# Rescheduling the first LSTM step's state work and the LSTM weight transposes in the graph-convolution pipeline

A Trainium2 kernel in raw Bass, reviewed for correctness before it was run.

## The reference

~~~python
import numpy as np
import jax
import jax.numpy as jnp
def _softmax(x, axis=-1):
    return jax.nn.softmax(x, axis=axis)
def _gelu(x):
    return jax.nn.gelu(x, approximate=True)
def _silu(x):
    return jax.nn.silu(x)
def _sigmoid(x):
    return jax.nn.sigmoid(x)
def _layernorm(x, axis=-1, eps=1e-05):
    m = jnp.mean(x, axis=axis, keepdims=True)
    v = jnp.var(x, axis=axis, keepdims=True)
    return (x - m) / jnp.sqrt(v + eps)
def _scatter_add(tgt, idx, src, axis=0):
    return tgt.at[idx].add(src)
def _segment_sum(src, seg, n):
    return jax.ops.segment_sum(src, seg, n)
kernel_name = 'mk_adj_resnorm_d2_adj_r2_3860de'
def setup_inputs(seed: int=0):
    np.random.seed(seed)
    _w = jnp.asarray
    def _rec_inputs():
        import jax
        import jax.numpy as jnp
        _gk = jax.random.key(seed)
        x = -0.000125 + 0.9999 * jax.random.normal(jax.random.fold_in(_gk, 1), (64, 128, 128), jnp.float32)
        _w = (1.0 + jnp.arange(128, dtype=jnp.float32)) ** (-0.5)
        _w = _w / _w.mean()
        _pij = jnp.clip(0.015625 * _w[:, None] * _w[None, :], 0.0, 1.0)
        _a = jax.random.uniform(jax.random.fold_in(_gk, 2), (128, 128)) < _pij
        _a = jnp.logical_or(_a, jnp.swapaxes(_a, -1, -2))
        _a = jnp.logical_or(_a, jnp.eye(128, dtype=bool))
        _af = _a.astype(jnp.float32)
        _af = _af * jax.random.uniform(jax.random.fold_in(_gk, 3), (128, 128), jnp.float32, 0.05, 0.000488281)
        adj = _af
        return (x, adj)
    x, adj = _rec_inputs()
    def _L0_gnn_setup():
        import jax, jax.numpy as jnp
        import numpy as np
        B, T, D, H = (64, 1024, 128, 128)
        MAX_SKIP = 4
        def _lstm_last(Wih, Whh, bih, bhh, xs):
            N, _, Hd = xs.shape
            bias = bih + bhh
            def step(carry, x_t):
                h, c = carry
                g = x_t @ Wih.T + h @ Whh.T + bias
                i, f, gg, o = jnp.split(g, 4, axis=-1)
                c = jax.nn.sigmoid(f) * c + jax.nn.sigmoid(i) * jnp.tanh(gg)
                h = jax.nn.sigmoid(o) * jnp.tanh(c)
                return ((h, c), None)
            init = (jnp.zeros((N, Hd), xs.dtype), jnp.zeros((N, Hd), xs.dtype))
            (h_last, _), _ = jax.lax.scan(step, init, jnp.swapaxes(xs, 0, 1))
            return h_last
        key = jax.random.key(seed)
        ks = jax.random.split(key, 8)
        s = 0.05
        x = jax.random.normal(ks[0], (B, T, D), jnp.float32)
        adj = jax.random.uniform(ks[1], (T, T), jnp.float32) / T
        Wg0 = jax.random.normal(ks[2], (D, H), jnp.float32) * s
        bg0 = jnp.zeros((H,), jnp.float32)
        Wg1 = jax.random.normal(ks[3], (H, H), jnp.float32) * s
        bg1 = jnp.zeros((H,), jnp.float32)
        Wih = jax.random.normal(ks[4], (MAX_SKIP, 4 * H, H), jnp.float32) * s
        Whh = jax.random.normal(ks[5], (MAX_SKIP, 4 * H, H), jnp.float32) * s
        bih = jax.random.normal(ks[6], (MAX_SKIP, 4 * H), jnp.float32) * s
        bhh = jax.random.normal(ks[7], (MAX_SKIP, 4 * H), jnp.float32) * s
        return dict(x=x, adj=adj, Wg0=Wg0, bg0=bg0, Wg1=Wg1, bg1=bg1, Wih=Wih, Whh=Whh, bih=bih, bhh=bhh)
    _L0_gnn_all = _L0_gnn_setup()
    _L0_gnn_in = {k: v for k, v in _L0_gnn_all.items() if k in ('Wg0', 'bg0', 'Wg1', 'bg1', 'Wih', 'Whh', 'bih', 'bhh')}
    del _L0_gnn_all
    def _L1_gnn_setup():
        import jax, jax.numpy as jnp
        import numpy as np
        B, N, IN_DIM, OUT_DIM, H = (2, 2048, 128, 128, 4)
        HEAD_DIM = OUT_DIM // H
        EDGE_P = 0.01
        key = jax.random.key(seed)
        k1, k2, k3 = jax.random.split(key, 3)
        h = jax.random.normal(k1, (B, N, IN_DIM), dtype=jnp.float32)
        W = jax.random.normal(k2, (IN_DIM, 3 * OUT_DIM), dtype=jnp.float32) / np.sqrt(IN_DIM)
        adj = (jax.random.uniform(k3, (N, N)) < EDGE_P).astype(jnp.float32)
        adj = jnp.maximum(adj, jnp.eye(N, dtype=jnp.float32))
        return {'h': h, 'W': W, 'adj': adj}
    _L1_gnn_all = _L1_gnn_setup()
    _L1_gnn_in = {k: v for k, v in _L1_gnn_all.items() if k in ('W',)}
    del _L1_gnn_all
    return {'x': x, 'adj': adj, 'L0_gnn_Wg0': _L0_gnn_in['Wg0'], 'L0_gnn_bg0': _L0_gnn_in['bg0'], 'L0_gnn_Wg1': _L0_gnn_in['Wg1'], 'L0_gnn_bg1': _L0_gnn_in['bg1'], 'L0_gnn_Wih': _L0_gnn_in['Wih'], 'L0_gnn_Whh': _L0_gnn_in['Whh'], 'L0_gnn_bih': _L0_gnn_in['bih'], 'L0_gnn_bhh': _L0_gnn_in['bhh'], 'L1_gnn_W': _L1_gnn_in['W']}
def reference(x, adj, L0_gnn_Wg0, L0_gnn_bg0, L0_gnn_Wg1, L0_gnn_bg1, L0_gnn_Wih, L0_gnn_Whh, L0_gnn_bih, L0_gnn_bhh, L1_gnn_W):
    import jax
    import jax.numpy as jnp
    def _L0_gnn_ref(x, adj, Wg0, bg0, Wg1, bg1, Wih, Whh, bih, bhh):
        import jax, jax.numpy as jnp
        import numpy as np
        B, T, D, H = (64, 1024, 128, 128)
        MAX_SKIP = 4
        def _lstm_last(Wih, Whh, bih, bhh, xs):
            N, _, Hd = xs.shape
            bias = bih + bhh
            def step(carry, x_t):
                h, c = carry
                g = x_t @ Wih.T + h @ Whh.T + bias
                i, f, gg, o = jnp.split(g, 4, axis=-1)
                c = jax.nn.sigmoid(f) * c + jax.nn.sigmoid(i) * jnp.tanh(gg)
                h = jax.nn.sigmoid(o) * jnp.tanh(c)
                return ((h, c), None)
            init = (jnp.zeros((N, Hd), xs.dtype), jnp.zeros((N, Hd), xs.dtype))
            (h_last, _), _ = jax.lax.scan(step, init, jnp.swapaxes(xs, 0, 1))
            return h_last
        h = jax.nn.relu(jnp.einsum('ts,bsh->bth', adj, x @ Wg0 + bg0))
        h = jax.nn.relu(jnp.einsum('ts,bsh->bth', adj, h @ Wg1 + bg1))
        Bv, Tv, Hd = h.shape
        for p in range(1, MAX_SKIP + 1):
            nw = Tv // p
            wins = h[:, :nw * p, :].reshape(Bv * nw, p, Hd)
            last = _lstm_last(Wih[p - 1], Whh[p - 1], bih[p - 1], bhh[p - 1], wins)
            idx = jnp.arange(nw) * p + (p - 1)
            h = h.at[:, idx, :].set(last.reshape(Bv, nw, Hd))
        return h
    def _L1_gnn_ref(h, W, adj):
        import jax, jax.numpy as jnp
        import numpy as np
        B, N, IN_DIM, OUT_DIM, H = (2, 2048, 128, 128, 4)
        HEAD_DIM = OUT_DIM // H
        EDGE_P = 0.01
        Bn, Nn, _ = h.shape
        qkv = h @ W
        qkv = qkv.reshape(Bn, Nn, 3, H, HEAD_DIM).transpose(2, 0, 3, 1, 4)
        q, k, v = (qkv[0], qkv[1], qkv[2])
        mask = jnp.where(adj == 0, -jnp.inf, 0.0)
        scores = jnp.einsum('bhid,bhjd->bhij', q, k) / np.sqrt(HEAD_DIM) + mask
        attn = jax.nn.softmax(scores, axis=-1)
        out = jnp.einsum('bhij,bhjd->bhid', attn, v)
        return out.transpose(0, 2, 1, 3).reshape(Bn, Nn, OUT_DIM)
    x = _layernorm(x + _L0_gnn_ref(x, adj, L0_gnn_Wg0, L0_gnn_bg0, L0_gnn_Wg1, L0_gnn_bg1, L0_gnn_Wih, L0_gnn_Whh, L0_gnn_bih, L0_gnn_bhh), axis=-1)
    x = _layernorm(x + _L1_gnn_ref(x, L1_gnn_W, adj), axis=-1)
    return x
_drawn_inputs = setup_inputs
def setup_inputs(seed=0):
    import zlib
    import numpy as np
    out = dict(_drawn_inputs(seed))
    spreads = {'L0_gnn_bg0': (0.0, 0.8), 'L0_gnn_bg1': (0.0, 0.8)}
    factors = {'L0_gnn_Wg0': 8.0, 'L0_gnn_Wg1': 8.0, 'L0_gnn_Wih': 8.0, 'L0_gnn_Whh': 8.0}
    for name, (base, spread) in spreads.items():
        noise = np.random.default_rng([zlib.crc32(name.encode()), seed]).standard_normal(out[name].shape)
        drawn = base * np.exp(spread * noise) if base else spread * noise
        out[name] = jnp.asarray(drawn.astype(out[name].dtype))
    for name, factor in factors.items():
        out[name] = (out[name] * factor).astype(out[name].dtype)
    return out
~~~

## The kernel before

This version passed the check below.

Parts that the change does not touch are left out, as marked.

~~~python
from contextlib import ExitStack
import concourse.bass as bass
from concourse import mybir
class Turn:
    def __init__(self, number, register=None, stride=0):
        self.number, self.register, self.stride = number, register, stride
    def times(self, per, plus=0):
        fixed = self.number * per + plus
        return fixed if self.register is None else self.register * (self.stride * per) + fixed
    def ring(self, size, later=0):
        return (self.number + later) % size
def turns(engine, first, loop_from, loop_to, last, unroll):
    for n in range(first, loop_from):
        yield Turn(n)
    with engine.Fori(0, (loop_to - loop_from + 1) // unroll) as i:
        for u in range(unroll):
            yield Turn(loop_from + u, i, unroll)
    for n in range(loop_to + 1, last + 1):
        yield Turn(n)
class Step:
    def __init__(self, p, k, stream, start, done, forgets):
        self.p, self.k, self.stream, self.start, self.done, self.forgets = p, k, stream, start, done, forgets
        self.first, self.last = k == 0, k == p - 1
def gnn_lstm_attention(nc, x, adj, Wg0, bg0, Wg1, bg1, Wih, Whh, bih, bhh, Wqkv, out):
    F32, F32R = mybir.dt.float32, mybir.dt.float32r
    ALU, ACT, AX_X = mybir.AluOpType, mybir.ActivationFunctionType, mybir.AxisListType.X
    B, T, D = x.shape
    SKIPS = Wih.shape[0]
    HEADS, HD = 4, D // 4
    EPS = 1e-5
    MASKED = -3e38
    GB = 4
    GC = GB * T
    NG = B // GB
    BANK = 512
    GATE_I, GATE_F, GATE_G, GATE_O = range(4)
    FIRST_STEP = (GATE_I, GATE_G, GATE_O)
    LATER_STEP = (GATE_F, GATE_I, GATE_G, GATE_O)
    VW = 64
    TILE_GRAPHS = {1: 4, 2: 8, 3: 8, 4: 16}
    WINDOWS = {p: T // p for p in TILE_GRAPHS}
    COLS = {p: TILE_GRAPHS[p] * WINDOWS[p] for p in TILE_GRAPHS}
    PAIRS = {p: B // (2 * TILE_GRAPHS[p]) for p in TILE_GRAPHS}
# ... lines 44 to 48 left out
    ALL_STEPS = total
    PAIR_GROUPS = 2 * TILE_GRAPHS[SKIPS] // GB
    WEIGHT_LOADS = 7
    SPARE = 4
# ... lines 53 to 55 left out
    with ctx:
        def sb(name, shape, dt=F32):
            return ctx.enter_context(nc.sbuf_tensor(name, shape, dt))
        def sem(name):
            return ctx.enter_context(nc.semaphore(name))
# ... lines 61 to 64 left out
        bank = ctx.enter_context(nc.psum_tensor("bank", [128, 8, BANK], F32))
# ... lines 66 to 127 left out
        LAST_SHARE = range(GB - 1, GB)
        AX, H0, U, H1 = range(4)
        GATES_AT = 4
        TRANSPOSES, K_AND_V, Q, SCORES, PROB_T, WEIGHED = 0, 1, 2, 3, 5, 6
# ... lines 132 to 148 left out
        h0_made = counter("h0_made")
        h0_biased = counter("h0_biased")
        h0_out = counter("h0_out")
        u_made = counter("u_made")
        u_out = counter("u_out")
        h1_made = counter("h1_made")
        h1_out = counter("h1_out")
# ... lines 156 to 159 left out
        term_made = counter("term_made")
        cell_made = counter("cell_made")
        tanh_made = counter("tanh_made")
        state_made = counter("state_made")
        state_hi_made = counter("state_hi_made")
        state_lo_made = counter("state_lo_made")
        ones_made = sem("ones_made")
        res_in = sem("res_in")
        hsum_made = counter("hsum_made")
        ht_made = counter("ht_made")
        resid_made = counter("resid_made")
        bn_made = [counter(f"bn_made_{norm}") for norm in "12"]
        mom_made = [counter(f"mom_made_{norm}") for norm in "12"]
        eps_made = [counter(f"eps_made_{norm}") for norm in "12"]
        rstd_made = [counter(f"rstd_made_{norm}") for norm in "12"]
        shift_made = [counter(f"shift_made_{norm}") for norm in "12"]
        x1_made = counter("x1_made")
        x1t_made = counter("x1t_made")
        x1t_out = counter("x1t_out")
        k_made = counter("k_made")
        k_spread = counter("k_spread")
        q_made = counter("q_made")
        q_out = counter("q_out")
        v_made = counter("v_made")
        v_out = counter("v_out")
        scores_made = counter("scores_made")
        masked_made = counter("masked_made")
        max_made = counter("max_made")
        prob_made = counter("prob_made")
        probt_made = counter("probt_made")
        probt_out = counter("probt_out")
        weighed_made = counter("weighed_made")
        rec_made = counter("rec_made")
        attended_made = counter("attended_made")
        y_made = counter("y_made")
        out_made = counter("out_made")
        last_out = sem("last_out")
        stored = [counter(f"stored_{n}") for n in "012"]
        def graph_turns(engine):
            return turns(engine, 0, 4, NG - 1, NG + 3, 2)
        def attention_turns(engine):
            return turns(engine, 0, 2, NG - 3, NG + 1, 3)
        def exists(turn, back=0):
            return 0 <= turn.number - back < NG
        def slot_exists(g, b, back):
            return 0 <= g.number * GB + b - back < B
        def ring_back(g, b, back):
            n = g.number * GB + b - back
            return (n // GB) % 3, n % GB
        def seq_cols(seq, s):
            p = s.p
            tile = seq[:, bass.ds(s.start, TILE_GRAPHS[p] * T)]
            if p == 1:
                return tile
            if T % p == 0:
                return tile.rearrange("d (w p) -> d w p", p=p)[:, :, s.k]
            return tile.rearrange("d (b t) -> d b t", t=T)[:, :, s.k:s.k + p * (WINDOWS[p] - 1) + 1:p]
        def shaped(ap, p):
            ap = ap[:, 0:COLS[p]]
            return ap if T % p == 0 else ap.rearrange("d (b w) -> d b w", w=WINDOWS[p])
        def first_lstm_step(g):
            return Step(1, 0, g.ring(2), g.times(GC, -4 * GC), g.times(1, -3), None)
        def step_of(p, pair, k, stream):
            width = TILE_GRAPHS[p] * T
            return Step(p, k, stream, pair.times(2 * width, stream * width),
                        pair.times(2 * p, STEPS_BEFORE[p] + 2 * k + stream + 1),
                        pair.times(2 * (p - 1), FORGETS_BEFORE[p] + 2 * (k - 1) + stream + 1))
        def step_before(s, pair):
            if s.stream == 1:
                return step_of(s.p, pair, s.k, 0)
            if not s.first:
                return step_of(s.p, pair, s.k - 1, 1)
            if pair.number > 0:
                return step_of(s.p, Turn(pair.number - 1, pair.register, pair.stride), s.p - 1, 1)
            return step_of(s.p - 1, Turn(PAIRS[s.p - 1] - 1), s.p - 2, 1) if s.p > 2 else None
        def lstm_pairs(engine, p):
            yield Turn(0)
            with engine.Fori(0, PAIRS[p] - 1) as i:
                yield Turn(1, i, 1)
        SLOTS_AFTER = {0: [0], 2: [1], 3: [2, 3], 5: [4], 6: [5, 6, 7]}
        PE_SLOTS_AFTER = {**SLOTS_AFTER, 6: [5, 6], 7: [7]}
        POOL_SLOTS_AFTER = {0: [0], 2: [1], 3: [2, 3, 4], 6: [5, 6, 7, 8]}
        def lstm_phase(engine, lstm_step, attention_slot, slots_after=SLOTS_AFTER):
            for p in range(2, SKIPS):
                for pair in lstm_pairs(engine, p):
                    for k in range(p):
                        for stream in (0, 1):
                            lstm_step(step_of(p, pair, k, stream), pair)
            for pair in (Turn(0), Turn(1)):
                for k in range(SKIPS):
                    for stream in (0, 1):
                        lstm_step(step_of(SKIPS, pair, k, stream), pair)
                        if pair.number == 1:
                            for slot in slots_after.get(2 * k + stream, []):
                                attention_slot(Turn(slot // GB - 2), slot % GB)
        def transfers(turn, later=0):
            return turn.times(8, 8 * later + 16 - 8 * turn.ring(2, later))
        def stores_before(turn):
            stores = 16 * ((turn.number - 2) // 3)
            return stores if turn.register is None else turn.register * (16 * turn.stride // 3) + stores
        WT = [("ih", 0)] + [(kind, p) for p in range(1, SKIPS) for kind in ("ih", "hh")]
        WT_TURN = {2: (None, 0), NG: (1, 2), NG + 1: (3, 4), NG + 2: (5, 6)}
        WT_BANK = (4, AX, AX, AX, H0, AX, H0)
        def weights_now(turn, late_in_turn):
            n = WT_TURN.get(turn.number, (None, None))[late_in_turn]
            return [] if n is None else [n]
        def matrix_at(n):
            kind, p = WT[n]
            return 4 * (p if kind == "ih" else SKIPS + p - 1)
        def lstm_weights(kind, p):
            return (wih_hi[:, p], wih_lo[:, p]) if kind == "ih" else (whh_hi[:, p - 1], whh_lo[:, p - 1])
        def alone(engine):
            engine.sem_inc(carrier, 1)
        def by_head(ap):
            return ap.rearrange("p (h c) -> p h c", h=HEADS)
        def by_graph(ap):
            return ap.rearrange("p (b c) -> p b c", b=GB)
        def of(n, width=T):
            return slice(n * width, (n + 1) * width)
        block = ctx.enter_context(nc.Block())
        @block.sync
        def _(sp):
            sp.dma_start(adj_nat[:], adj).then_inc(adj_in, 16)
            def load_x(g):
                sp.wait_ge(ax_made, seen(g.times(1, -1)))
                sp.dma_start(by_graph(x_tile[:, g.ring(2)]),
                             x[bass.ds(g.times(GB), GB)].rearrange("b t d -> t b d")).then_inc(x_in[g.ring(2)], 16)
            sp.dma_start(by_graph(x_tile[:, 0]), x[0:GB].rearrange("b t d -> t b d")).then_inc(x_in[0], 16)
            sp.dma_start(by_graph(x_tile[:, 1]), x[GB:2 * GB].rearrange("b t d -> t b d")).then_inc(x_in[1], 16)
            sp.dma_start(w0[:], Wg0).then_inc(weights_in, 16)
            sp.dma_start(b0_rows[:], bg0.rearrange("(o d) -> o d", o=1).broadcast_to([128, D])).then_inc(weights_in, 16)
            load_x(Turn(2))
            sp.dma_start(w_nat[:, 0:BANK].rearrange("k (g d) -> k g d", d=D),
                         Wih[0].rearrange("(g k) d -> k g d", g=4)).then_inc(first_lstm_in, 16)
            load_x(Turn(3))
            sp.dma_start(w_nat[:, BANK:4 * BANK].rearrange("k (n d) -> k n d", d=D),
                         Wih[1:SKIPS].rearrange("p (g k) d -> k (p g) d", g=4)).then_inc(lstm_in, 16)
            sp.dma_start(w_nat[:, 4 * BANK:7 * BANK].rearrange("k (n d) -> k n d", d=D),
                         Whh[1:SKIPS].rearrange("p (g k) d -> k (p g) d", g=4)).then_inc(lstm_in, 16)
            for g in turns(sp, 4, 4, NG - 1, NG - 1, 2):
                load_x(g)
            sp.wait_ge(h1_lo, seen(NG))
            for g in turns(sp, -2, 2, NG - 3, NG + 1, 3):
                if exists(g, -2):
                    sp.wait_ge(resid_made, seen(g.times(1, 2)))
                    sp.dma_start(by_graph(x_res), x[bass.ds(g.times(GB, 2 * GB), GB)].rearrange("b t d -> t b d")).then_inc(res_in, 16)
                if exists(g, 2):
                    sp.wait_ge(out_made, seen(g.times(1, -1)))
                    if g.number >= NG:
                        sp.wait_ge(last_out, g.number + 1 - NG)
                    sp.dma_start(out[bass.ds(g.times(GB, -2 * GB), GB)].rearrange("b t d -> t b d"),
                                 by_graph(out_tile[:, g.ring(3, -2)])).then_inc(stored[g.ring(3, -2)], 16)
            for n in range(3):
                sp.wait_ge(stored[n], seen(16 * len(range(n, NG, 3))))
        @block.gpsimd
        def _(pool):
            nc.gpsimd.memset(ident[:], 1.0).then_inc(consts_made, 1)
            pool.wait_ge(consts_made, 1)
            nc.gpsimd.affine_select(out=ident[:], in_=ident[:], compare_op=ALU.is_equal, fill=0.0, base=0,
                                    pattern=[[-1, 128]], channel_multiplier=1).then_inc(consts_made, 1)
            for s in counters:
                pool.sem_inc(s, SPARE)
            nc.gpsimd.memset(eps[:], EPS)
            nc.gpsimd.memset(minus_half[:], -0.5)
            def lstm_step(s, pair=None):
                pool.wait_ge(state_hi_made, seen(s.done))
                alone(pool)
# ... lines 327 to 341 left out
            for g in graph_turns(pool):
                for n in weights_now(g, 0):
                    weights_lo(n)
                if exists(g, 3):
                    pool.wait_ge(h1_hi, seen(g.times(1, -2)))
                    alone(pool)
                    cols = bass.ds(g.times(GC, -3 * GC), GC)
                    nc.gpsimd.tensor_tensor(seq_lo[:, cols], h1[:, g.ring(2, -3)],
                                            seq_hi[:, cols].bitcast(F32), ALU.subtract).then_inc(h1_lo, 1)
                for n in weights_now(g, 1):
                    weights_lo(n)
                if exists(g, 4):
                    lstm_step(first_lstm_step(g))
            def inverse_deviation(norm, count):
                pool.wait_ge(mom_made[norm], seen(count))
# ... lines 357 to 364 left out
            def attention_slot(g, b):
                if b == 0 and exists(g, -2):
                    if g.number == -2:
                        pool.wait_ge(state_lo_made, seen(STEPS_BEFORE[SKIPS] + 2 * SKIPS))
                    elif g.number == PAIR_GROUPS - 2:
                        pool.wait_ge(state_lo_made, seen(ALL_STEPS))
                    pool.wait_ge(ht_made, seen(g.times(1, 2)))
                    alone(pool)
                    cols = bass.ds(g.times(GC, 2 * GC), GC)
                    nc.gpsimd.tensor_tensor(h_sum, seq_hi[:, cols].bitcast(F32),
                                            seq_lo[:, cols].bitcast(F32), ALU.add).then_inc(hsum_made, 1)
# ... lines 376 to 384 left out
                if b == 2 and exists(g, 2):
# ... lines 386 to 388 left out
                    normalize(1, out_tile[:, g.ring(3, -2)], y[:, g.ring(3, -2)], out_made,
                              LAST_SHARE if g.number >= NG else range(GB))
                if b == 3 and exists(g, -2):
                    pool.wait_ge(shift_made[0], seen(g.times(1, 3)))
# ... lines 393 to 402 left out
        def _(act):
# ... lines 404 to 414 left out
            def tanh_of_cell(s):
                act.wait_ge(cell_made, seen(s.done))
                nc.scalar.activation(tanh_cell[:, s.stream, 0:COLS[s.p]], cell[:, s.stream, 0:COLS[s.p]],
                                     ACT.Tanh, scale=0.5).then_inc(tanh_made, 1)
            def activate_gates(s, before=None):
                if before and not s.first:
                    tanh_of_cell(before)
# ... lines 422 to 427 left out
            def halve_weights(n):
                act.wait_ge(wt_made, n + 1)
                act.wait_ge(wt_lo, seen(n - 1))
                nc.scalar.activation(w_half[:, n % 2], bank[:, WT_BANK[n]], ACT.Copy, scale=0.5).then_inc(wt_half, 1)
            for g in graph_turns(act):
                for n in weights_now(g, 0):
                    halve_weights(n)
                if exists(g):
                    act.wait_ge(ax_made, seen(g.times(1, 1)))
                    act.wait_ge(h0_made, seen(g.times(1, -1)))
                    nc.scalar.activation(ax_sb[:, g.ring(2)], bank[:, AX], ACT.Copy).then_inc(ax_out, 1)
                if exists(g, 1):
                    act.wait_ge(h0_biased, seen(g.times(1, 0)))
                    act.wait_ge(u_made, seen(g.times(1, -2)))
                    nc.scalar.activation(h0[:, g.ring(2, -1)], h0_pre[:, 0], ACT.Relu).then_inc(h0_out, 1)
# ... lines 443 to 450 left out
                if exists(g, 4):
                    activate_gates(first_lstm_step(g))
                    tanh_of_cell(first_lstm_step(g))
            def attention_slot(g, b):
                if slot_exists(g, b, 1):
# ... lines 456 to 495 left out
        def _(dve):
# ... lines 497 to 502 left out
            dve.wait_ge(weights_in, 16 * WEIGHT_LOADS)
            nc.vector.tensor_tensor(b_sum[:], b_in[:, 0], b_in[:, 1], ALU.add).then_inc(bsum_made, 1)
            dve.wait_ge(setup_mm, 2)
            nc.vector.tensor_copy(b0_term[:], bank[:, 5, 0:T]).then_inc(setup_out, 1)
            dve.wait_ge(setup_mm, 3)
            by_gate = bank[:, 6, 0:SKIPS * 4].rearrange("u (p g) -> u p g", g=4)
            to_gate = gate_bias[:].rearrange("u (p g) -> u p g", g=4)
            nc.vector.tensor_scalar(to_gate[:, :, GATE_I:GATE_G], by_gate[:, :, GATE_I:GATE_G], 0.5, None, ALU.mult)
            nc.vector.tensor_copy(to_gate[:, :, GATE_G], by_gate[:, :, GATE_G])
            nc.vector.tensor_scalar(to_gate[:, :, GATE_O], by_gate[:, :, GATE_O], 0.5, None, ALU.mult).then_inc(setup_out, 1)
            dve.wait_ge(mask_made, 1)
            dve.wait_ge(setup_out, 2)
            def cell_of(s):
                stream, c = s.stream, COLS[s.p]
                new = cell[:, stream, 0:c] if s.first else added[:, stream, 0:c]
                if not s.first:
                    dve.wait_ge(gate_active[GATE_F], seen(s.forgets))
                    nc.vector.scalar_tensor_tensor(kept[:, stream, 0:c], gates[:, stream, GATE_F, 0:c], 1.0,
                                                   cell[:, stream, 0:c], ALU.add, ALU.mult)
                dve.wait_ge(gate_active[GATE_I], seen(s.done))
                dve.wait_ge(gate_active[GATE_G], seen(s.done))
                nc.vector.scalar_tensor_tensor(new, gates[:, stream, GATE_I, 0:c], 1.0, gates[:, stream, GATE_G, 0:c],
                                               ALU.add, ALU.mult).then_inc(cell_made if s.first else term_made, 1)
                if not s.first:
                    dve.wait_ge(term_made, seen(s.forgets))
                    nc.vector.scalar_tensor_tensor(cell[:, stream, 0:c], kept[:, stream, 0:c], 0.5,
                                                   added[:, stream, 0:c], ALU.mult, ALU.add).then_inc(cell_made, 1)
            def state_of(s):
                stream, c = s.stream, COLS[s.p]
                dve.wait_ge(gate_active[GATE_O], seen(s.done))
                dve.wait_ge(tanh_made, seen(s.done))
                dve.wait_ge(state_lo_made, seen(s.done - 2))
                nc.vector.scalar_tensor_tensor(state[:, stream, 0:c], gates[:, stream, GATE_O, 0:c], 1.0,
                                               tanh_cell[:, stream, 0:c], ALU.add, ALU.mult).then_inc(state_made, 1)
                dve.wait_ge(state_made, seen(s.done))
                alone(dve)
                into = seq_cols(seq_hi, s) if s.last else shaped(state_hi[:, stream], s.p)
                nc.vector.tensor_copy(into, shaped(state[:, stream], s.p)).then_inc(state_hi_made, 1)
            def lstm_step(s, pair):
                cell_of(s)
                if s.first and s.stream == 0 and step_before(s, pair):
                    state_of(step_before(s, pair))
                if not (s.last and s.stream == 1) or s.p == SKIPS and pair.number == 1:
                    state_of(s)
            def weights_hi(n):
                dve.wait_ge(wt_half, seen(n + 1))
                nc.vector.tensor_copy(lstm_weights(*WT[n])[0], w_half[:, n % 2]).then_inc(wt_hi, 1)
            for g in graph_turns(dve):
                for n in weights_now(g, 0):
                    weights_hi(n)
                if exists(g, 1):
                    dve.wait_ge(h0_made, seen(g.times(1, 0)))
                    dve.wait_ge(h0_out, seen(g.times(1, -1)))
                    nc.vector.tensor_tensor(by_graph(h0_pre[:, 0]), by_graph(bank[:, H0]), rows_of(b0_term[:], GB),
                                            ALU.add).then_inc(h0_biased, 1)
                if exists(g, 2):
                    dve.wait_ge(u_made, seen(g.times(1, -1)))
                    dve.wait_ge(h1_made, seen(g.times(1, -3)))
                    nc.vector.tensor_tensor(by_graph(u_sb[:, g.ring(2, -2)]), by_graph(bank[:, U]), rows_of(b1_rows[:], GB),
                                            ALU.add).then_inc(u_out, 1)
                if exists(g, 3):
                    dve.wait_ge(h1_out, seen(g.times(1, -2)))
                    alone(dve)
                    nc.vector.tensor_copy(seq_hi[:, bass.ds(g.times(GC, -3 * GC), GC)],
                                          h1[:, g.ring(2, -3)]).then_inc(h1_hi, 1)
                for n in weights_now(g, 1):
                    weights_hi(n)
                if exists(g, 4):
                    cell_of(first_lstm_step(g))
                    state_of(first_lstm_step(g))
            def moments_of(norm, src, count, last_group=False):
                for b in range(GB):
                    if last_group:
                        dve.wait_ge(y_made, seen(B - GB + b + 1))
                    last = nc.vector.bn_stats(stats[:, b], src[:, of(b)])
                last.then_inc(bn_made[norm], 1)
                dve.wait_ge(bn_made[norm], seen(count))
                alone(dve)
                for b in range(GB):
                    last = nc.vector.bn_aggr(moments[:, norm, b], stats[:, b])
                last.then_inc(mom_made[norm], 1)
            def shift_of(norm, count):
                dve.wait_ge(rstd_made[norm], seen(count))
                nc.vector.scalar_tensor_tensor(shift[:, norm], moments[:, norm, :, 0], -1.0, rstd[:, norm],
                                               ALU.mult, ALU.mult).then_inc(shift_made[norm], 1)
            def attention_slot(g, b):
                if b == 3 and exists(g, -2):
                    shift_of(0, g.times(1, 3))
                if slot_exists(g, b, 4):
                    m, done = b % 2, g.times(GB, b - 3)
                    dve.wait_ge(weighed_made, seen(done))
                    weighed = bank[:, WEIGHED + m, 0:HEADS * VW].rearrange("p (h w) -> p h w", h=HEADS)
                    nc.vector.reciprocal(rec[:, m], weighed[:, :, HD]).then_inc(rec_made, 1)
                    dve.wait_ge(rec_made, seen(done))
                    dve.wait_ge(y_made, seen(g.times(GB, b - 5)))
                    nc.vector.tensor_tensor(attended[:, m].rearrange("p (h w) -> p h w", h=HEADS),
                                            weighed[:, :, 0:HD],
                                            rec[:, m].rearrange("p (h o) -> p h o", o=1).broadcast_to([128, HEADS, HD]),
                                            ALU.mult).then_inc(attended_made, 1)
                if slot_exists(g, b, 0):
                    m = b % 2
                    dve.wait_ge(scores_made, seen(g.times(GB, b + 1)))
                    dve.wait_ge(prob_made, seen(g.times(GB, b - 1)))
                    nc.vector.tensor_tensor(by_head(masked[:, m]), by_head(bank[:, SCORES + m]),
                                            rows_of(mask[:], HEADS), ALU.add).then_inc(masked_made, 1)
                    dve.wait_ge(masked_made, seen(g.times(GB, b + 1)))
                    nc.vector.tensor_reduce(neg_max[:, m], by_head(masked[:, m]), AX_X, ALU.max,
                                            negate=True).then_inc(max_made, 1)
                if b == 0 and exists(g, 2):
                    if g.number <= NG:
                        dve.wait_ge(y_made, seen(g.times(GB, -GB)))
                    moments_of(1, y[:, g.ring(3, -2)], g.times(1, -1), last_group=g.number == NG + 1)
                if b == 1 and exists(g, -2):
                    dve.wait_ge(ht_made, seen(g.times(1, 3)))
                    dve.wait_ge(res_in, g.times(16, 48))
                    dve.wait_ge(x1_made, seen(g.times(1, 2)))
                    nc.vector.scalar_tensor_tensor(resid, bank[:, TRANSPOSES], 0.5, x_res,
                                                   ALU.mult, ALU.add).then_inc(resid_made, 1)
                    dve.wait_ge(resid_made, seen(g.times(1, 3)))
                    moments_of(0, resid, g.times(1, 3))
                if b == 2 and exists(g, 2):
                    shift_of(1, g.times(1, -1))
                if b == 2 and g.number >= NG:
                    dve.wait_ge(shift_made[1], seen(g.number - 1))
                    dve.wait_ge(stored[g.ring(3, -2)], seen(stores_before(g)))
                    for n in range(LAST_SHARE[0]):
                        last = nc.vector.tensor_scalar(out_tile[:, g.ring(3, -2), of(n)], y[:, g.ring(3, -2), of(n)], rstd[:, 1, n:n + 1],
                                                       shift[:, 1, n:n + 1], ALU.mult, ALU.add)
                    last.then_inc(last_out, 1)
                if b == 0 and exists(g):
# ... lines 633 to 637 left out
                                          bank[:, K_AND_V].rearrange("p (n w) -> p n w", w=HD)).then_inc(v_out, 1)
            lstm_phase(dve, lstm_step, attention_slot)
            for g in attention_turns(dve):
                for b in range(GB):
                    attention_slot(g, b)
        @block.tensor
        def _(pe):
            pe.wait_ge(consts_made, 2)
            pe.wait_ge(adj_in, 16)
            nc.tensor.transpose(bank[:, 4, 0:T], adj_nat[:], ident[:]).then_inc(setup_mm, 1)
            def per_graph(out_bank, stationary, moving, made):
                for b in range(GB):
                    last = nc.tensor.matmul(bank[:, out_bank, of(b)], stationary[:, of(b)], moving, start=True, stop=True)
                last.then_inc(made, 1)
            def product(dst, hi, lo, x_hi, x_lo, start, stop, x_lo_made=None):
                nc.tensor.matmul(dst, hi, x_hi, start=start, stop=False)
                nc.tensor.matmul(dst, lo, x_hi, start=False, stop=False)
                if x_lo_made:
                    pe.wait_ge(*x_lo_made)
                return nc.tensor.matmul(dst, hi, x_lo, start=False, stop=stop)
            def lstm_step(s, pair=None):
                order = FIRST_STEP if s.first else LATER_STEP
                lo_made = None
                if s.first:
                    if s.p == 1:
                        pe.wait_ge(h1_hi, seen(s.done))
                        lo_made = h1_lo, seen(s.done)
                    elif s.p == 2:
                        pe.wait_ge(wt_lo, seen(len(WT)))
                        pe.wait_ge(state_lo_made, seen(pair.times(4, 2 * s.stream + 2)))
                    elif s.p == 3:
                        pe.wait_ge(state_lo_made, seen(pair.times(4, STEPS_BEFORE[2] + 3 + s.stream)))
                    else:
                        pe.wait_ge(state_lo_made, seen(pair.times(12, STEPS_BEFORE[3] + 6 + 6 * s.stream)))
                for gate in order:
                    pe.wait_ge(gate_active[gate], seen((s.forgets if gate == GATE_F else s.done) - 1))
                    last = product(shaped(bank[:, GATES_AT + gate], s.p), wih_hi[:, s.p - 1, of(gate, D)],
                                   wih_lo[:, s.p - 1, of(gate, D)], seq_cols(seq_hi, s), seq_cols(seq_lo, s),
                                   True, s.first, lo_made if gate == order[0] else None)
                    if s.first:
                        last.then_inc(gate_made[gate], 1)
                if not s.first:
                    pe.wait_ge(state_hi_made, seen(s.done - 2))
                    lo_made = state_lo_made, seen(s.done - 2)
                    for gate in order:
                        product(shaped(bank[:, GATES_AT + gate], s.p), whh_hi[:, s.p - 2, of(gate, D)],
                                whh_lo[:, s.p - 2, of(gate, D)], shaped(state_hi[:, s.stream], s.p),
                                shaped(state_lo[:, s.stream], s.p), False, True,
                                lo_made if gate == order[0] else None).then_inc(gate_made[gate], 1)
            def transpose_weights(n):
                if n == 0:
                    pe.wait_ge(first_lstm_in, 16)
                else:
                    pe.wait_ge(lstm_in, 32)
                if n == 0:
                    pe.wait_ge(setup_out, 1)
                elif WT_BANK[n] in WT_BANK[:n]:
                    pe.wait_ge(wt_half, seen(max(m for m in range(n) if WT_BANK[m] == WT_BANK[n]) + 1))
                elif WT_BANK[n] == AX:
                    pe.wait_ge(ax_out, seen(NG))
                else:
                    pe.wait_ge(h0_biased, seen(NG))
                for gate in range(4):
                    last = nc.tensor.transpose(bank[:, WT_BANK[n], of(gate, D)],
                                               w_nat[:, of(matrix_at(n) + gate, D)], ident[:])
                last.then_inc(wt_made, 1)
            for g in graph_turns(pe):
                for n in weights_now(g, 0):
                    transpose_weights(n)
                if exists(g):
                    if g.number == 0:
                        pe.wait_ge(setup_out, 1)
                    pe.wait_ge(x_in[g.ring(2)], transfers(g))
                    pe.wait_ge(ax_out, seen(g.times(1, 0)))
                    per_graph(AX, x_tile[:, g.ring(2)], adj_t[:], ax_made)
                if g.number == 1:
                    pe.wait_ge(weights_in, 16 * WEIGHT_LOADS)
                    nc.tensor.matmul(bank[:, 5, 0:T], b0_rows[:], adj_t[:], start=True, stop=True).then_inc(setup_mm, 1)
                    pe.wait_ge(bsum_made, 1)
                    nc.tensor.transpose(bank[:, 6, 0:SKIPS * 4], b_sum[:], ident[0:SKIPS * 4, 0:SKIPS * 4]).then_inc(setup_mm, 1)
                if exists(g, 1):
                    pe.wait_ge(ax_out, seen(g.times(1, 0)))
                    pe.wait_ge(h0_biased, seen(g.times(1, -1)))
                    nc.tensor.matmul(bank[:, H0], w0[:], ax_sb[:, g.ring(2, -1)], start=True, stop=True).then_inc(h0_made, 1)
                if exists(g, 2):
                    pe.wait_ge(h0_out, seen(g.times(1, -1)))
                    pe.wait_ge(u_out, seen(g.times(1, -2)))
                    per_graph(U, h0[:, g.ring(2, -2)], w1[:], u_made)
                if exists(g, 3):
                    pe.wait_ge(u_out, seen(g.times(1, -2)))
                    pe.wait_ge(h1_out, seen(g.times(1, -3)))
                    per_graph(H1, u_sb[:, g.ring(2, -3)], adj_t[:], h1_made)
                for n in weights_now(g, 1):
                    transpose_weights(n)
                if exists(g, 4):
                    if g.number == 4:
                        pe.wait_ge(wt_lo, seen(1))
                        pe.wait_ge(setup_out, 3)
                    lstm_step(first_lstm_step(g))
            def attention_slot(g, b):
                if slot_exists(g, b, 0):
                    m, now = b % 2, g.ring(3)
                    if b == 0:
                        pe.wait_ge(k_spread, seen(g.times(1, 1)))
                        pe.wait_ge(q_out, seen(g.times(1, 1)))
                    if g.number == 0 and b == 1:
                        pe.wait_ge(gate_active[GATE_O], seen(ALL_STEPS))
                    pe.wait_ge(masked_made, seen(g.times(GB, b - 1)))
                    nc.tensor.matmul(by_head(bank[:, SCORES + m]), q_t[:, now, of(b)],
                                     k_exp[:, now, :, of(b)], start=True, stop=True).then_inc(scores_made, 1)
                if slot_exists(g, b, 2):
                    m = b % 2
                    pe.wait_ge(prob_made, seen(g.times(GB, b - 1)))
                    pe.wait_ge(probt_out, seen(g.times(GB, b - 2)))
                    for h in range(HEADS):
                        last = nc.tensor.transpose(by_head(bank[:, PROB_T])[:, h], by_head(prob[:, m])[:, h], ident[:])
                    last.then_inc(probt_made, 1)
                if b == 1 and exists(g, -2):
                    pe.wait_ge(hsum_made, seen(g.times(1, 3)))
                    pe.wait_ge(x1t_out, seen(g.times(1, 2)))
                    for n in range(GB):
                        last = nc.tensor.transpose(bank[:, TRANSPOSES, of(n)], h_sum[:, of(n)], ident[:])
# ... lines 760 to 790 left out
_INS = ["x", "adj", "L0_gnn_Wg0", "L0_gnn_bg0", "L0_gnn_Wg1", "L0_gnn_bg1", "L0_gnn_Wih", "L0_gnn_Whh",
        "L0_gnn_bih", "L0_gnn_bhh", "L1_gnn_W"]
def kernel(**inputs):
# ... lines 794 to 799 left out
    for name in _INS:
        a = _np.ascontiguousarray(inputs[name])
        arrays[f"in_{name}"] = a
        args.append(nc.dram_tensor(f"in_{name}", a.shape, _mybir.dt.from_np(a.dtype), kind="ExternalInput").ap())
    out = nc.dram_tensor("out_x", inputs["x"].shape, _mybir.dt.from_np(_np.dtype("float32")), kind="ExternalOutput").ap()
# ... lines 805 to 808 left out
~~~

## The change

In the graph pipeline the Vector engine finished each group's single-step LSTM (window length 1) in the turn that computed its cell, so it waited there for the tanh from ScalarE. The change splits the two. `cell_of` stays four turns behind the group, and `state_of` moves one turn later, after that turn's bias additions, with one more `state_of` after the last turn. Six of the seven weight transposes, n = 1 to 6, are spread over turns NG to NG+3, using the AX, H0 and U banks as they fall free.

~~~diff
--- before.py
+++ after.py
@@ -216,10 +216,10 @@
             return tile.rearrange("d (b t) -> d b t", t=T)[:, :, s.k:s.k + p * (WINDOWS[p] - 1) + 1:p]
         def shaped(ap, p):
             ap = ap[:, 0:COLS[p]]
             return ap if T % p == 0 else ap.rearrange("d (b w) -> d b w", w=WINDOWS[p])
-        def first_lstm_step(g):
-            return Step(1, 0, g.ring(2), g.times(GC, -4 * GC), g.times(1, -3), None)
+        def first_lstm_step(g, back=4):
+            return Step(1, 0, g.ring(2, -back), g.times(GC, -back * GC), g.times(1, 1 - back), None)
         def step_of(p, pair, k, stream):
             width = TILE_GRAPHS[p] * T
             return Step(p, k, stream, pair.times(2 * width, stream * width),
                         pair.times(2 * p, STEPS_BEFORE[p] + 2 * k + stream + 1),
@@ -257,10 +257,10 @@
         def stores_before(turn):
             stores = 16 * ((turn.number - 2) // 3)
             return stores if turn.register is None else turn.register * (16 * turn.stride // 3) + stores
         WT = [("ih", 0)] + [(kind, p) for p in range(1, SKIPS) for kind in ("ih", "hh")]
-        WT_TURN = {2: (None, 0), NG: (1, 2), NG + 1: (3, 4), NG + 2: (5, 6)}
-        WT_BANK = (4, AX, AX, AX, H0, AX, H0)
+        WT_TURN = {2: (None, 0), NG: (1, None), NG + 1: (2, 3), NG + 2: (4, 5), NG + 3: (None, 6)}
+        WT_BANK = (4, AX, AX, H0, AX, H0, U)
         def weights_now(turn, late_in_turn):
             n = WT_TURN.get(turn.number, (None, None))[late_in_turn]
             return [] if n is None else [n]
         def matrix_at(n):
@@ -559,8 +559,10 @@
                     dve.wait_ge(u_made, seen(g.times(1, -1)))
                     dve.wait_ge(h1_made, seen(g.times(1, -3)))
                     nc.vector.tensor_tensor(by_graph(u_sb[:, g.ring(2, -2)]), by_graph(bank[:, U]), rows_of(b1_rows[:], GB),
                                             ALU.add).then_inc(u_out, 1)
+                if exists(g, 5):
+                    state_of(first_lstm_step(g, 5))
                 if exists(g, 3):
                     dve.wait_ge(h1_out, seen(g.times(1, -2)))
                     alone(dve)
                     nc.vector.tensor_copy(seq_hi[:, bass.ds(g.times(GC, -3 * GC), GC)],
@@ -568,9 +570,9 @@
                 for n in weights_now(g, 1):
                     weights_hi(n)
                 if exists(g, 4):
                     cell_of(first_lstm_step(g))
-                    state_of(first_lstm_step(g))
+            state_of(first_lstm_step(Turn(NG + 4), 5))
             def moments_of(norm, src, count, last_group=False):
                 for b in range(GB):
                     if last_group:
                         dve.wait_ge(y_made, seen(B - GB + b + 1))
@@ -694,10 +696,12 @@
                 elif WT_BANK[n] in WT_BANK[:n]:
                     pe.wait_ge(wt_half, seen(max(m for m in range(n) if WT_BANK[m] == WT_BANK[n]) + 1))
                 elif WT_BANK[n] == AX:
                     pe.wait_ge(ax_out, seen(NG))
+                elif WT_BANK[n] == H0:
+                    pe.wait_ge(h0_biased, seen(NG))
                 else:
-                    pe.wait_ge(h0_biased, seen(NG))
+                    pe.wait_ge(u_out, seen(NG))
                 for gate in range(4):
                     last = nc.tensor.transpose(bank[:, WT_BANK[n], of(gate, D)],
                                                w_nat[:, of(matrix_at(n) + gate, D)], ident[:])
                 last.then_inc(wt_made, 1)
~~~

## The check

The check is the build for the chip, then a run in the instruction-level simulator with its race detector on. The run must end, and the outputs must be finite and agree with the reference within bounds. The ways it can end:

A. it passes
B. a data race: two accesses to the same memory (SBUF, PSUM or DRAM) that nothing orders, a PSUM bank conflict among them
C. a semaphore race: a wait that different increments can meet, or an increment or clear that is not ordered with a wait and can change what the wait sees
D. deadlock or hang: instructions wait on each other for ever, whether the build finds the cycle, the simulator stops, or the run times out
E. NaN or inf turns up in an output or on the way
F. wrong values: finite, but they differ from the reference by more than the check allows
G. a read of memory that was never written or still holds another tile's data, or an access out of bounds
H. the build refuses the kernel: no space, an operand or instruction that the hardware rules do not allow, or a check of the builder such as low-precision accumulation
I. the chip stops the program with an error

## The review, before the run

With B = 64 and GB = 4, NG = 16. `graph_turns` is `turns(engine, 0, 4, NG - 1, NG + 3, 2)`. Turns 0 to 3 are unrolled, turns 4 to 15 are a hardware loop of six trips with two turns per trip, and turns 16 to 19 are unrolled.

**Least trusted place: `if exists(g, 5): state_of(first_lstm_step(g, 5))` inside that loop.** `exists` is Python and tests only `turn.number - back`. Inside the loop `number` is the first-trip value, 4 or 5, from `Turn(loop_from + u, i, unroll)`. The runtime register plays no part in the test.

- u = 0 has number 4. 4 - 5 = -1, so `exists` is false and no `state_of` is emitted for turns 4, 6, 8, 10, 12 or 14. That is right for turn 4 only.
- u = 1 has number 5. 5 - 5 = 0, so it is emitted for turns 5, 7, ..., 15, which are groups 0, 2, ..., 10.
- Turns 16 to 19 cover groups 11 to 14. The added call with `Turn(NG + 4)` covers group 15.

Groups 1, 3, 5, 7 and 9 never get `state_of`. The deepest stage in the old code was `exists(g, 4)`, which is true at number 4, so `loop_from` = 4 was sufficient. A stage five turns back needs a later loop start.

**Counts, trip by trip** (all relative to the SPARE offset):

- Trip 0, turn 5: `done` = 5 - 4 = 1. `state_made` becomes 1, `wait_ge(state_made, seen(1))` passes, and `state_hi_made` becomes 1.
- GpSimd at turn 4 takes group 0, so `state_lo_made` becomes 1. At turn 5 it makes group 2's `h1_lo`, then waits for `state_hi_made` 2 for group 1.
- Trip 1, turn 6: DVE emits no `state_of` and runs `cell_of` for group 2.
- Trip 1, turn 7: `state_of` runs with `done` = 2·1 + 1 = 3. Its waits on `gate_active[GATE_O]` and `tanh_made` at 3 can be met, and `state_lo_made` needs only 1. The operation raises `state_made` to 2. Then `dve.wait_ge(state_made, seen(s.done))` asks for 3.

The only increment of `state_made` is in `state_of`, on this same stalled engine. DVE stops for good and the copy that increments `state_hi_made` never issues. GpSimd stays blocked at group 1. It never reaches group 3's `h1_lo`, so PE stops at group 3's low product. The run cannot end.

**Could a race or bad value come first?** The buffers reused before the stall are ordered.

- `tanh_cell` stream 0: ACT rewrites it for group 2 only after `cell_made` 3. DVE issues that increment after group 0's `state_of`, which waited for its own completion.
- `gates` stream 0: ACT's turn 6 first waits for `h0_biased` at 6. DVE raises that in turn 6, also after group 0's `state_of`.
- `state` stream 0: group 2's write waits for `state_lo_made` 1, by which time GpSimd has read group 0.
- `seq_hi`: group 0's late state copy and turn 5's `h1` copy use different column ranges.

**Step arithmetic.** `first_lstm_step(g, 5)` gives ring(2, -5), column offset -5·GC and count turn - 4. For a given group these match the values at back = 4.

**Weight schedule, safe on inspection.**

- n = 1 and 2 use AX at turns 16 and 17. The first waits for `ax_out` 16 and the second for `wt_half` 2.
- n = 3 takes H0 late in turn 17, after `h0_biased` 16 from turn 16.
- n = 4 and 5 reuse AX and H0 in turn 18, behind `wt_half` 3 and 4.
- n = 6 takes U in turn 19, behind `u_out` 16, which DVE makes in turn 17.
- All seven are transposed once. The p = 2 step still waits for `wt_lo` at `len(WT)`. The loop numbers 4 and 5 are not keys of `WT_TURN`.

**Shapes, dtypes and numerics.** No operand shape, dtype, access pattern or formula changes, so the build has nothing new to refuse.

Chances: A 2%, B 2%, C 1%, D 92%, E 0.5%, F 1.5%, G 0.5%, H 0.5%, I 0%.

Forecast: D

## The result

The version deadlocked.

~~~text
DeadlockException: Deadlock detected!
simulate(): machine quiescent with 7 timeline(s) still parked — deadlock:
  core 0 I-1912: parked on SemWait { wait: SyncWait { sync_type: semaphore, id: 138, ant_name: Some("state_made"), wait_mode: sem_ge_reg, wait_value: None, wait_reg: Some("DVE_tmp_1877") }, receive_overhead_ns: 11 }
  core 0 I-308: parked on SemWait { wait: SyncWait { sync_type: semaphore, id: 139, ant_name: Some("state_hi_made"), wait_mode: sem_ge_reg, wait_value: None, wait_reg: Some("Pool_tmp_268") }, receive_overhead_ns: 8 }
  core 0 I-3328: parked on SemWait { wait: SyncWait { sync_type: semaphore, id: 126, ant_name: Some("h1_lo"), wait_mode: sem_ge_reg, wait_value: None, wait_reg: Some("PE_tmp_3252") }, receive_overhead_ns: 12 }
  core 0 I-5127: parked on SemWait { wait: SyncWait { sync_type: semaphore, id: 116, ant_name: Some("ax_made"), wait_mode: sem_ge_reg, wait_value: None, wait_reg: Some("SP_tmp_71") }, receive_overhead_ns: 0 }
  core 0 I-932: parked on SemWait { wait: SyncWait { sync_type: semaphore, id: 127, ant_name: Some("gate_made_i"), wait_mode: sem_ge_reg, wait_value: None, wait_reg: Some("Activation_tmp_898") }, receive_overhead_ns: 8 }
  core 0 I-934: parked on DeviceAcquire { device: Engine { engine: Activation, component: WAIT_STAGE }, role: OTHER, parts: DeviceParts { mask: 65535, mode: 0 } }
  core 0 I-936: parked on DeviceAcquire { device: Engine { engine: Activation, component: WAIT_STAGE }, role: OTHER, parts: DeviceParts { mask: 65535, mode: 0 } }
  Core 0: DVE waits for an instruction of its own.
  The program has branches, so an instruction said to be still to come may never run.
  Core 0: DVE is stuck at I-1912 (EventSemaphore, just before kernel.py:540): state_made (Sem138) is 6 and must be >= 7. DVE I-1910 (TensorScalarPtr, kernel.py:535) adds 1 on each pass of its loop, and DVE is stuck in that loop at I-1912; 41 more instructions would add to it.
  Core 0: SP is stuck at I-5127 (FusedRegOps, just before kernel.py:285): ax_made (Sem116) is 12 and must be >= 13. PE I-3245 (Matmult, kernel.py:652) adds 1 on each pass of its loop, and PE is stuck in that loop at I-3328; 1 more instruction would add to it.
  Core 0: PE is stuck at I-3328 (RegisterAlu, just before kernel.py:659): h1_lo (Sem126) is 7 and must be >= 8. PL I-272 (TensorTensor, kernel.py:349) adds 1 on each pass of its loop, and PL is stuck in that loop at I-308; 4 more instructions would add to it.
[cut]
~~~

## The repair

A later version passed the same check. Against the failing version:

~~~diff
--- before.py
+++ after.py
@@ -190,19 +190,19 @@
         probt_out = counter("probt_out")
         weighed_made = counter("weighed_made")
         rec_made = counter("rec_made")
         attended_made = counter("attended_made")
         y_made = counter("y_made")
         out_made = counter("out_made")
         last_out = sem("last_out")
         stored = [counter(f"stored_{n}") for n in "012"]
         def graph_turns(engine):
-            return turns(engine, 0, 4, NG - 1, NG + 3, 2)
+            return turns(engine, 0, 6, NG - 1, NG + 3, 2)
         def attention_turns(engine):
             return turns(engine, 0, 2, NG - 3, NG + 1, 3)
         def exists(turn, back=0):
             return 0 <= turn.number - back < NG
         def slot_exists(g, b, back):
             return 0 <= g.number * GB + b - back < B
         def ring_back(g, b, back):
             n = g.number * GB + b - back
             return (n // GB) % 3, n % GB
~~~

## Why

**The fault.** The change adds a stage five turns back, `if exists(g, 5): state_of(first_lstm_step(g, 5))`, to a hardware loop that still starts at turn 4: `turns(engine, 0, 4, NG - 1, NG + 3, 2)`. `exists` is Python and runs while the loop body is built. It tests `turn.number`, which in the loop is the first trip's number, 4 or 5.

For number 4, 4 - 5 is negative, so no `state_of` is emitted for any even turn of the loop. For number 5 it is emitted, and it serves groups 0, 2, 4, 6, 8 and 10. Turns 16 to 19 and the call after the loop serve groups 11 to 15. Groups 1, 3, 5, 7 and 9 get none.

**The arithmetic.** The tool's values agree with an offset of `SPARE = 4` in `seen`, whose definition is not printed. Turns 0 to 3 emit no `state_of`, so every early increment of `state_made` comes from the loop, one per trip.

- Trip 0, turn 5: group 0, `done` = 1. The semaphore goes to 5 and the wait passes.
- Trip 1, turn 7: group 2, `done` = 2·1 + 1 = 3. The semaphore goes to 6. The next wait, `dve.wait_ge(state_made, seen(s.done))`, asks for 7.

This is the message: "state_made (Sem138) is 6 and must be >= 7".

**Order on each engine, then who waits.**

- DVE: group 1's increment belongs in turn 6, before the wait, and was never emitted. All other increments still to come lie after the wait on DVE itself. DVE therefore waits for itself.
- GpSimd: turn 5 makes group 2's `h1_lo` (semaphore 4 + 3 = 7) and then waits on `state_hi_made` for group 1. The increment it lacks comes from the copy after DVE's parked wait. Group 3's `h1_lo` belongs to GpSimd's turn 6, after its own parked wait.
- PE: turn 7 makes group 7's `ax_made` (4 + 8 = 12) and then waits for group 3's `h1_lo`, at 8. GpSimd holds that.
- SP: it waits for `ax_made` 13, which PE makes in turn 8, after its parked wait.
- ACT: it waits on `gate_made_i`, which PE raises after the low product it is stuck before.

**The repair.** The only line changed is in `graph_turns`: the loop starts at 6. Turns 4 and 5 are now built one by one, so turn 4 rightly has no `state_of` and turn 5 has group 0's. In the loop, numbers 6 and 7 give 1 and 2, so both halves of the body emit `state_of`. Every group gets one, and the count reaches each `done` in turn.

DVE, GpSimd, PE and ACT all use `graph_turns`, so they move together. Ten turns remain in the loop, which makes five trips of two. A start at 5 would leave eleven turns; `// unroll` would give five trips and drop turn 15 (not run).

This is a cure: the missing instructions now exist, and no wait was weakened. The later version passed with everything else of the change kept. The new `WT_TURN` and `WT_BANK`, the `u_out` wait, the `back` argument and the trailing `state_of` call therefore did not have to change to cure the deadlock.

**Not settled.** The value of `state_hi_made` is not in the printed part of the message. What the outputs would have been without the stall is not run. By the code, five groups would have missed their state write into `seq_hi`.

## On a chip

It would hang on a chip too: DVE would wait for a count of `state_made` that only its own later instructions can raise. This rests on the code and on the Trainium skill's "Debugging Trainium Hangs", which lists unsatisfiable semaphore waits among the causes of hangs; no chip run is shown.

## The review in hindsight

The review was right. The deciding step was to ask what `exists` sees inside the hardware loop: "`number` is the first-trip value, 4 or 5, from `Turn(loop_from + u, i, unroll)`. The runtime register plays no part in the test." From this came the list of groups with no `state_of`.

It then counted trip by trip to the stalled wait: two increments against a `done` of 3 in turn 7. The tool shows the same as 6 against 7. Its account of GpSimd held at group 1 and PE held at group 3's low product also matches the parked waits and the values 7 for `h1_lo` and 12 for `ax_made`.

It also named the cure's direction, "A stage five turns back needs a later loop start". It found the new weight schedule safe, and the passing version kept that schedule. No real flaw stands out.

## What to carry to other kernels

When a pipelined loop gains a deeper stage, check that the loop's first trip lies deep enough for that stage: a Python guard on the trip number is decided once, at build time, for all trips. Moving the loop's start must also leave a whole number of unrolled bodies. For each counted semaphore, list which turns really emit the increment, and compare the sum at the second trip with the wait there.
